# First unit's handling of the first batch and weight pair in the gate/up stage, with its step schedule

A Trainium2 kernel in Tile, reviewed for correctness before it was run.

## The reference

~~~python
import numpy as np
import jax
import jax.numpy as jnp
def _softmax(x, axis=-1):
    return jax.nn.softmax(x, axis=axis)
def _gelu(x):
    return jax.nn.gelu(x, approximate=True)
def _silu(x):
    return jax.nn.silu(x)
def _sigmoid(x):
    return jax.nn.sigmoid(x)
def _layernorm(x, axis=-1, eps=1e-05):
    m = jnp.mean(x, axis=axis, keepdims=True)
    v = jnp.var(x, axis=axis, keepdims=True)
    return (x - m) / jnp.sqrt(v + eps)
def _scatter_add(tgt, idx, src, axis=0):
    return tgt.at[idx].add(src)
def _segment_sum(src, seg, n):
    return jax.ops.segment_sum(src, seg, n)
kernel_name = 'mk_cond_resid_d1_seqx_r4_d36b50'
def setup_inputs(seed: int=0):
    np.random.seed(seed)
    _w = jnp.asarray
    def _rec_inputs():
        import jax
        import jax.numpy as jnp
        _rk = jax.random.key(seed)
        x = -0.0005207 + 1.001 * jax.random.normal(jax.random.fold_in(_rk, 1), (8, 512, 256), jnp.float32)
        _lenS = 512 - jax.random.randint(jax.random.fold_in(_rk, 7), (8,), 0, max(1, 512 // 4) + 1, jnp.int32)
        _lenS2 = 512 - jax.random.randint(jax.random.fold_in(_rk, 8), (8,), 0, max(1, 512 // 4) + 1, jnp.int32)
        fside_Bx8_0 = jax.random.uniform(jax.random.fold_in(_rk, 11), (8, 8), jnp.float32, 0.0, 0.556406)
        condB_sharedgateprob = jax.random.uniform(jax.random.fold_in(_rk, 12), (8,), jnp.float32, 0.0, 0.794948)
        return (x, fside_Bx8_0, condB_sharedgateprob)
    x, fside_Bx8_0, condB_sharedgateprob = _rec_inputs()
    def _L0_cond_setup():
        import jax, jax.numpy as jnp
        import numpy as np
        E, B, S, D, F = (8, 2, 256, 256, 1024)
        key = jax.random.key(seed)
        ks = jax.random.split(key, 9)
        sc_d = 1.0 / np.sqrt(D)
        sc_f = 1.0 / np.sqrt(F)
        hidden_states = jax.random.normal(ks[0], (B, S, D), dtype=jnp.float32)
        gating_probs = jax.nn.softmax(jax.random.normal(ks[1], (B, E), dtype=jnp.float32), axis=-1)
        shared_gate_prob = jax.nn.sigmoid(jax.random.normal(ks[2], (B, 1), dtype=jnp.float32))
        Wg = jax.random.normal(ks[3], (E, D, F), dtype=jnp.float32) * sc_d
        Wu = jax.random.normal(ks[4], (E, D, F), dtype=jnp.float32) * sc_d
        Wd = jax.random.normal(ks[5], (E, F, D), dtype=jnp.float32) * sc_f
        Sg = jax.random.normal(ks[6], (D, F), dtype=jnp.float32) * sc_d
        Su = jax.random.normal(ks[7], (D, F), dtype=jnp.float32) * sc_d
        Sd = jax.random.normal(ks[8], (F, D), dtype=jnp.float32) * sc_f
        return {'hidden_states': hidden_states, 'gating_probs': gating_probs, 'shared_gate_prob': shared_gate_prob, 'Wg': Wg, 'Wu': Wu, 'Wd': Wd, 'Sg': Sg, 'Su': Su, 'Sd': Sd}
    _L0_cond_all = _L0_cond_setup()
    _L0_cond_in = {k: v for k, v in _L0_cond_all.items() if k in ('Wg', 'Wu', 'Wd', 'Sg', 'Su', 'Sd')}
    del _L0_cond_all
    return {'x': x, 'fside_Bx8_0': fside_Bx8_0, 'condB_sharedgateprob': condB_sharedgateprob, 'L0_cond_Wg': _L0_cond_in['Wg'], 'L0_cond_Wu': _L0_cond_in['Wu'], 'L0_cond_Wd': _L0_cond_in['Wd'], 'L0_cond_Sg': _L0_cond_in['Sg'], 'L0_cond_Su': _L0_cond_in['Su'], 'L0_cond_Sd': _L0_cond_in['Sd']}
def reference(x, fside_Bx8_0, condB_sharedgateprob, L0_cond_Wg, L0_cond_Wu, L0_cond_Wd, L0_cond_Sg, L0_cond_Su, L0_cond_Sd):
    import jax
    import jax.numpy as jnp
    def _L0_cond_ref(hidden_states, gating_probs, shared_gate_prob, Wg, Wu, Wd, Sg, Su, Sd):
        import jax, jax.numpy as jnp
        import numpy as np
        E, B, S, D, F = (8, 2, 256, 256, 1024)
        h = hidden_states
        g = jnp.einsum('bsd,edf->ebsf', h, Wg)
        u = jnp.einsum('bsd,edf->ebsf', h, Wu)
        expert_outs = jnp.einsum('ebsf,efd->ebsd', jax.nn.silu(g) * u, Wd)
        expert_output = jnp.einsum('be,ebsd->bsd', gating_probs, expert_outs)
        shared = jnp.einsum('bsf,fd->bsd', jax.nn.silu(h @ Sg) * (h @ Su), Sd)
        sg = shared_gate_prob[:, :, None]
        return (1.0 - sg) * expert_output + sg * shared
    x = x + _L0_cond_ref(x, fside_Bx8_0, condB_sharedgateprob[:, None], L0_cond_Wg, L0_cond_Wu, L0_cond_Wd, L0_cond_Sg, L0_cond_Su, L0_cond_Sd)
    return x
~~~

## The kernel before

This version passed the check below.

~~~python
from contextlib import ExitStack
import concourse.bass as bass
import concourse.tile as tile
from concourse import mybir
from concourse.bass import ts
from concourse.masks import make_identity
from concourse._compat import with_exitstack
F32 = mybir.dt.float32
AF = mybir.ActivationFunctionType
ALU = mybir.AluOpType
PSUM = bass.MemoryType.PSUM
@with_exitstack
def kernel_body(
    ctx: ExitStack,
    tc: tile.TileContext,
    x: bass.AP,
    gates: bass.AP,
    shared_gate: bass.AP,
    Wg: bass.AP,
    Wu: bass.AP,
    Wd: bass.AP,
    Sg: bass.AP,
    Su: bass.AP,
    Sd: bass.AP,
    out: bass.AP,
):
    nc = tc.nc
    B, S, D = x.shape
    E, _, F = Wg.shape
    P = 128
    NT = S // P
    NE = E + 1
    NI = 4
    GRP = F // (NI * P)
    NH = B // NI
    CI = (0.0, 1.0, -1.0, 2.0)
    PAIRS = ((1, 0), (0, 2), (3, 0), (1, 2), (3, 1), (3, 2))
    STARRED = 3
    OWN = (0, 1, 2, 3)
    const = ctx.enter_context(tc.tile_pool(name="const", bufs=1))
    wpool = ctx.enter_context(tc.tile_pool(name="w", bufs=5))
    atpool = ctx.enter_context(tc.tile_pool(name="at", bufs=3))
    upool = ctx.enter_context(tc.tile_pool(name="u", bufs=3))
    xpool = ctx.enter_context(tc.tile_pool(name="xp", bufs=4))
    vpool = ctx.enter_context(tc.tile_pool(name="v", bufs=3))
    bpool = ctx.enter_context(tc.tile_pool(name="b", bufs=2))
    ppool = ctx.enter_context(tc.tile_pool(name="p", bufs=6))
    ddpool = ctx.enter_context(tc.tile_pool(name="dd", bufs=8))
    hpool = ctx.enter_context(tc.tile_pool(name="h", bufs=11))
    sumpool = ctx.enter_context(tc.tile_pool(name="sum", bufs=8))
    tpool = ctx.enter_context(tc.tile_pool(name="t", bufs=2))
    apool = ctx.enter_context(tc.tile_pool(name="ap", bufs=1))
    zpool = ctx.enter_context(tc.tile_pool(name="z", bufs=6))
    spool = ctx.enter_context(tc.tile_pool(name="s", bufs=4))
    dpool = ctx.enter_context(tc.tile_pool(name="d", bufs=2))
    iopool = ctx.enter_context(tc.tile_pool(name="io", bufs=2))
    dram = ctx.enter_context(
        tc.tile_pool(name="dram", bufs=1, space=bass.MemoryType.DRAM)
    )
    ps_g = ctx.enter_context(tc.tile_pool(name="ps_g", bufs=3, space=PSUM))
    ps_o = ctx.enter_context(tc.tile_pool(name="ps_o", bufs=1, space=PSUM))
    ident = const.tile([P, P], F32, name="ident")
    make_identity(nc, ident)
    gp = nc.gpsimd
    ve = nc.vector
    def weights(e):
        return (Wg[e], Wu[e], Wd[e]) if e < E else (Sg, Su, Sd)
    coef = const.tile([P, NE, B], F32, name="coef")
    gt = const.tile([P, B, E], F32, name="gt")
    sgt = const.tile([P, B], F32, name="sgt")
    def load_gates():
        nc.scalar.dma_start(
            gt.rearrange("p b e -> p (b e)"),
            gates.rearrange("b e -> (b e)").partition_broadcast(P),
        )
        nc.scalar.dma_start(sgt, shared_gate.partition_broadcast(P))
    def make_coef():
        rest = const.tile([P, B], F32, name="rest")
        gp.tensor_scalar(rest, sgt, -1.0, 1.0, ALU.mult, ALU.add)
        for e in range(E):
            gp.tensor_tensor(coef[:, e, :], gt[:, :, e], rest, ALU.mult)
        gp.tensor_copy(coef[:, E, :], sgt)
    scratch = {}
    back = {}
    xhub = {}
    xdram = {}
    turned = [False, False]
    po_next = [0]
    held = [False, False]
    def new_po(name, turns=False):
        k = po_next[0]
        if held[k]:
            k = 1 - k
        if not turns:
            po_next[0] = 1 - k
        return ps_o.tile([P, S], F32, tag=f"po{k}", name=name), k
    def turn(bank, blocks):
        for t, block in enumerate(blocks):
            nc.tensor.transpose(bank[:, ts(t, P)], block, ident)
    def load_rows(pool, tag, b):
        rows = []
        for c in range(2):
            if pool is not iopool:
                t = pool.tile([P, 2, D], F32, tag=tag, name=f"xin{b}_{c}")
            elif c == 0:
                both = pool.tile([P, NT, D], F32, tag=tag, name=f"xin{b}")
            if pool is iopool:
                t = both[:, 2 * c : 2 * c + 2]
            nc.sync.dma_start(
                t, x[b].rearrange("(p t) d -> p t d", t=NT)[:, 2 * c : 2 * c + 2, :]
            )
            rows.append(t)
        return rows
    def squares(a, b, q):
        return a[b].rearrange("s (k q d) -> q s k d", k=2, d=32)[q]
    def load_turned(to, b):
        at = x[b].rearrange("(c r t) d -> r t c d", r=32, t=NT)
        for k in (1, 0):
            for q in range(4):
                nc.sync.dma_start(
                    to[k][ts(q, 32)].rearrange("r (t c d) -> r t c d", t=NT, d=32),
                    at[:, :, :, ts(4 * k + q, 32)],
                )
    def first_products(u, rows):
        xt = xhub[0, 0] = xpool.tile([P, 2, S], F32, tag="x", name="x0_0")
        banks = []
        for k in range(2):
            pt, n = new_po(f"ptx0_0_{k}")
            turned[n] = True
            banks.append(pt)
        for m in range(2):
            u.bank[0, 0, m] = new_bank(u, m, "c00")
        def half(t, c):
            return t.rearrange("d (l t h) -> d l t h", l=4, h=32)[:, :, 2 * c : 2 * c + 2]
        def bring(c, k):
            at = banks[k].rearrange("d (l t h) -> d t h l", l=4, h=32)
            for t in range(2):
                nc.tensor.transpose(at[:, 2 * c + t], rows[c][:, t, ts(k, P)], ident)
            (nc.scalar.copy if k else ve.tensor_copy)(half(xt[:, k], c), half(banks[k], c))
        def product(c, m):
            nc.tensor.matmul(
                half(u.bank[0, 0, m], c), u.raw[0][:, m, 0], half(xt[:, 0], c),
                start=c == 0, stop=True, skip_group_check=True,
            )
        bring(0, 0)
        bring(0, 1)
        product(0, 0)
        bring(1, 0)
        product(0, 1)
        bring(1, 1)
        product(1, 0)
        product(1, 1)
    def turn_x(h, rows):
        for i in range(1, NI):
            xt = xpool.tile([P, 2, S], F32, tag="x", name=f"x{h}_{i}")
            for n_, k in enumerate((1, 0)):
                pt, n = new_po(f"ptx{h}_{i}_{k}")
                at = pt.rearrange("d (l t h) -> d t h l", l=4, h=32)
                for t in range(NT):
                    nc.tensor.transpose(at[:, t], rows[i][t // 2][:, t % 2, ts(k, P)], ident)
                turned[n] = True
                if k == 1:
                    nc.scalar.copy(xt[:, 1], pt)
                else:
                    ve.scalar_tensor_tensor(
                        xt[:, 0], xt[:, 1], -CI[i], pt, ALU.mult, ALU.add
                    )
                if n_ == 1:
                    xhub[h, i] = xt
                yield
    def prepare(h):
        def tile_of(name):
            return iopool.tile([P, 2, S], F32, tag="io", name=f"{name}{h}")
        for i in range(NI):
            to = xdram[h, i] = dram.tile([P, 2, S], F32, tag=f"xd{h}_{i}", name=f"xd{h}_{i}")
            rows = [
                zpool.tile([P, S], F32, tag="z", name=f"xin{i}_{k}_{h}") for k in range(2)
            ]
            load_turned(rows, NI * h + i)
            yield
            yield
            both = tile_of(f"xt{i}_")
            for k in (1, 0):
                ve.transpose(both[:, k], rows[k])
                if k == 0 and CI[i] != 0.0:
                    ve.scalar_tensor_tensor(
                        both[:, 0], both[:, 1], -CI[i], both[:, 0], ALU.mult, ALU.add
                    )
                yield
            yield
            for k in (1, 0):
                nc.sync.dma_start(to[:, k], both[:, k])
            yield
        for p, (i, j) in enumerate(PAIRS):
            d = CI[i] - CI[j]
            to = dram.tile([P, 3, S], F32, tag=f"xs{h}_{p}", name=f"xs{h}_{p}")
            at = {}
            for n in (i, j):
                at[n] = tile_of(f"f{p}_{n}_")
                nc.sync.dma_start(at[n], xdram[h, n])
            yield
            yield
            v, B_i, B_j = at[i][:, 0], at[i][:, 1], at[j][:, 1]
            gp.tensor_tensor(v, v, at[j][:, 0], ALU.subtract)
            if d != 1.0:
                gp.tensor_scalar(v, v, 1.0 / d, 0.0, ALU.mult, ALU.add)
            yield
            gp.tensor_tensor(B_j, v, B_j, ALU.add)
            yield
            gp.tensor_tensor(B_i, v, B_i, ALU.add)
            yield
            yield
            yield
            for k, made in enumerate((v, B_j, B_i)):
                nc.sync.dma_start(to[:, k], made)
            scratch[h, p] = to
            yield
    def load_x(h, i):
        xhub[h, i] = xpool.tile([P, 2, S], F32, tag="x", name=f"x{h}_{i}")
        nc.sync.dma_start(xhub[h, i], xdram[h, i])
    def x_difference(u, p):
        i, j = PAIRS[p]
        v = vpool.tile([P, S], F32, tag="v", name=f"v{u.name}_{p}")
        if (u.h, p) not in scratch:
            d = CI[i] - CI[j]
            ve.tensor_sub(v, xhub[u.h, i][:, 0], xhub[u.h, j][:, 0])
            if d != 1.0:
                nc.scalar.mul(v, v, 1.0 / d)
        else:
            nc.sync.dma_start(v, scratch[u.h, p][:, 0])
        u.V[p] = v
    def x_sums(u, p):
        i, j = PAIRS[p]
        v = u.V[p]
        b = bpool.tile([P, 2, S], F32, tag="b", name=f"b{u.name}_{p}")
        if (u.h, p) not in scratch:
            ve.tensor_add(b[:, 0], v, xhub[u.h, j][:, 1])
            gp.tensor_tensor(b[:, 1], v, xhub[u.h, i][:, 1], ALU.add)
            scratch[u.h, p] = dram.tile(
                [P, 3, S], F32, tag=f"xs{u.h}_{p}", name=f"xs{u.h}_{p}"
            )
            u.store.append((scratch[u.h, p], v, b))
        else:
            nc.sync.dma_start(b, scratch[u.h, p][:, 1:3])
        u.VB[p] = b
    def store_forms(u):
        for to, v, b in u.store:
            nc.sync.dma_start(to[:, 0], v)
            nc.sync.dma_start(to[:, 1:3], b)
        u.store = []
    def touch_banks():
        banks = [
            pool.tile([P, S], F32, tag=tag, name=f"touch{tag}{k}")
            for pool, tag, n in ((ps_g, "g0", 3), (ps_g, "g1", 3), (ps_o, "po0", 1), (ps_o, "po1", 1))
            for k in range(n)
        ]
        zero = zpool.tile([P, 2 * S], mybir.dt.bfloat16, tag="z", name="zero")[:, :S]
        ve.memset(zero, 0.0)
        warm = const.tile([P, 1], F32, name="warm")
        nc.scalar.activation(warm, ident[:, 0:1], AF.Silu)
        for bank in banks:
            nc.tensor.matmul(bank, zero[:, 0:P], zero, start=True, stop=True)
    class Unit:
        pass
    units = []
    for h in range(NH):
        for e in range(NE):
            for g in range(GRP):
                u = Unit()
                u.n, u.h, u.e, u.g = len(units), h, e, g
                u.opens = e == 0 and g == 0
                u.closes = e == NE - 1 and g == GRP - 1
                u.name = f"{h}_{e}_{g}"
                u.raw, u.at, u.U, u.W, u.V, u.VB = {}, {}, {}, {}, {}, {}
                u.Ps, u.Ds, u.f, u.bank, u.h_ = {}, {}, {}, {}, {}
                u.sg, u.rows, u.cols, u.X, u.store = {}, {}, {}, {}, []
                u.sums = []
                u.ad, u.Ud, u.Wd = {}, {}, {}
                units.append(u)
    def load_w(u, i, queue=nc.sync):
        if i not in u.raw:
            u.raw[i] = wpool.tile([P, 2, 2, P], F32, tag="w", name=f"w{u.name}_{i}")
        t = u.raw[i]
        for m in range(2):
            queue.dma_start(
                t[:, m],
                weights(u.e)[m][:, ts(NI * u.g + i, P)].rearrange(
                    "(k p) f -> p k f", p=P
                ),
            )
    def make_at(u, i):
        raw = u.raw[i]
        if CI[i] == 0.0:
            u.at[i] = raw[:, :, 1]
            return
        t = atpool.tile([P, 2, P], F32, tag="at", name=f"at{u.name}_{i}")
        at_of(t, CI[i], raw[:, :, 0], raw[:, :, 1])
        u.at[i] = t
    def at_of(t, c, a, A):
        if c == -1.0:
            gp.tensor_tensor(t, A, a, ALU.subtract)
        else:
            gp.tensor_tensor(t, a, A, ALU.add)
            if c == 2.0:
                gp.tensor_tensor(t, t, a, ALU.add)
    def w_difference(u, p):
        i, j = PAIRS[p]
        U = upool.tile([P, 2, P], F32, tag="u", name=f"u{u.name}_{p}")
        gp.tensor_tensor(U, u.at[i], u.at[j], ALU.subtract)
        u.U[p] = U
    def w_sums(u, p):
        i, j = PAIRS[p]
        d = CI[i] - CI[j]
        W = bpool.tile([P, 2, 2, P], F32, tag="wb", name=f"wb{u.name}_{p}")
        a = [u.raw[k][:, :, 0] for k in (i, j)]
        if d != 1.0:
            for r in range(2):
                nc.scalar.mul(W[:, r], a[r], d)
                a[r] = W[:, r]
        gp.tensor_tensor(W[:, 0], u.U[p], a[0], ALU.subtract)
        gp.tensor_tensor(W[:, 1], a[1], u.U[p], ALU.subtract)
        u.W[p] = W
    def load_d(u):
        t = dpool.tile([P, NI, D], F32, tag="wd", name=f"wd{u.name}")
        r0 = NI * u.g * P
        nc.sync.dma_start(
            t, weights(u.e)[2][r0 : r0 + NI * P].rearrange("(c p) d -> p c d", p=P)
        )
        u.raw_d = t
    def make_ad(u):
        a, A = u.raw_d[:, :, 0:P], u.raw_d[:, :, P : 2 * P]
        t = dpool.tile([P, NI - 1, P], F32, tag="ad", name=f"ad{u.name}")
        for i in range(NI):
            u.ad[i] = A[:, i]
            if CI[i] != 0.0:
                u.ad[i] = t[:, i - 1]
                at_of(u.ad[i], CI[i], a[:, i], A[:, i])
        u.a2 = dpool.tile([P, NI, P], F32, tag="a2", name=f"a2{u.name}", bufs=1)
        gp.tensor_scalar(u.a2, a, 2.0, 0.0, ALU.mult, ALU.add)
    def d_forms(u, p):
        i, j = PAIRS[p]
        lo, hi = min(i, j), max(i, j)
        U = upool.tile([P, P], F32, tag="ud", name=f"ud{u.name}_{p}", bufs=6)
        gp.tensor_tensor(U, u.ad[i], u.ad[j], ALU.subtract)
        W = upool.tile([P, 2, P], F32, tag="wd", name=f"wd{u.name}_{p}", bufs=6)
        at, d = U.unsqueeze(1).to_broadcast([P, 2, P]), CI[i] - CI[j]
        for c, a in ((2.0, u.a2), (1.0, u.raw_d)):
            if d >= c:
                gp.tensor_tensor(W, at, a[:, lo : hi + 1 : hi - lo, 0:P], ALU.subtract)
                at, d = W, d - c
        u.Ud[p] = U
        u.Wd[p] = {lo: W[:, 0], hi: W[:, 1]}
    def new_bank(u, m, name, spare=False):
        if spare and u.n == 0:
            turned[m] = False
            return ps_o.tile([P, S], F32, tag=f"po{m}", name=f"{name}{m}_{u.name}")
        return ps_g.tile([P, S], F32, tag=f"g{m}", name=f"{name}{m}_{u.name}")
    def finish(u, m, i, j, bank):
        if m == 0:
            s = spool.tile([P, S], F32, tag="sg", name=f"sg{i}{j}_{u.name}")
            nc.scalar.activation(s, bank, AF.Silu)
            u.sg[i, j] = s
        else:
            b = NI * u.h + j
            t = hpool.tile([P, S], F32, tag="h", name=f"h{i}{j}_{u.name}")
            ve.scalar_tensor_tensor(
                t, u.sg[i, j], coef[:, u.e, b : b + 1], bank, ALU.mult, ALU.mult
            )
            u.h_[i, j] = t
    def P_step(u, i, m):
        if (i, i, m) not in u.bank:
            bank = u.bank[i, i, m] = new_bank(u, m, f"c{i}{i}", i == 3)
            nc.tensor.matmul(
                bank, u.raw[i][:, m, 0], xhub[u.h, i][:, 0], start=True, stop=True
            )
        bank = u.bank[i, i, m]
        if i < 3:
            t = ppool.tile([P, S], F32, tag="p", name=f"P{i}{m}_{u.name}")
            nc.scalar.copy(t, bank)
            u.Ps[i, m] = t
        for p, (k, j) in enumerate(PAIRS):
            if max(k, j) == i:
                o = u.Ps[min(k, j), m]
                t = o
                if i < 3:
                    t = zpool.tile([P, S], F32, tag="z", name=f"f{k}{j}{m}_{u.name}")
                if k == i:
                    ve.tensor_sub(t, o, bank)
                else:
                    ve.tensor_sub(t, bank, o)
                u.f[p, m] = t
    def Q_step(u, i, m):
        bank = u.bank[i, i, m]
        nc.tensor.matmul(
            bank, u.at[i][:, m], xhub[u.h, i][:, 1],
            start=False, stop=True, skip_group_check=True,
        )
        t = ddpool.tile([P, S], F32, tag="dd", name=f"D{i}{m}_{u.name}")
        u.Ds[i, m] = t
        if u.n == 0 and m == 1:
            nc.scalar.copy(t, bank)
        finish(u, m, i, i, bank)
        if u.n or m == 0:
            nc.scalar.copy(t, bank)
    def seed(u, p):
        i, j = PAIRS[p]
        for m in range(2):
            u.bank[j, i, m] = new_bank(u, m, f"c{j}{i}")
            nc.scalar.copy(u.bank[j, i, m], u.f[p, m])
    def R1_step(u, p, m):
        i, j = PAIRS[p]
        bank = u.bank[j, i, m]
        nc.tensor.matmul(
            bank, u.U[p][:, m], u.V[p], start=False, stop=True, skip_group_check=True
        )
        other = new_bank(u, m, f"c{i}{j}")
        u.bank[i, j, m] = other
        ve.tensor_sub(other, u.Ds[j, m], bank)
    def R_step(u, p, m, r):
        i, j = PAIRS[p] if r == 0 else PAIRS[p][::-1]
        bank = u.bank[i, j, m]
        nc.tensor.matmul(
            bank, u.W[p][:, r, m], u.VB[p][:, r],
            start=False, stop=True, skip_group_check=True,
        )
        if r == 1:
            ve.tensor_add(bank, bank, u.Ds[j, m])
        finish(u, m, i, j, bank)
    def h_sums(u, p):
        i, j = PAIRS[p]
        if not starred(u, p):
            return
        u.X[p] = tpool.tile([P, S], F32, tag="t", name=f"X{p}_{u.name}")
        ve.tensor_sub(u.X[p], u.h_[j, i], u.h_[i, j])
        for k, l in ((i, j), (j, i)):
            for which, n in (("rows", k), ("cols", l)):
                u.sums.append((which, n, (k, l)))
    def add_sum(u):
        which, n, at = u.sums.pop(0)
        sums = getattr(u, which)
        first = n not in sums
        if first:
            sums[n] = sumpool.tile([P, S], F32, tag="sum", name=f"{which}{n}_{u.name}")
        gp.tensor_tensor(sums[n], u.h_[n, n] if first else sums[n], u.h_[at], ALU.add)
    def flush_sums(u, which, n):
        while any(w == which and k == n for w, k, _ in u.sums):
            add_sum(u)
    def starred(u, p):
        return u.n + 1 < len(units) or p < STARRED
    def closes(u, p):
        return ending(u) and starred(u, p) or u.n + 2 == len(units) and p >= STARRED
    def ending(u):
        return u.closes and u.h + 1 == NH
    kept = {}
    def keep(u, acc, *keys):
        for key in keys:
            if key in acc:
                kept[key] = dram.tile(
                    [P, S], F32, tag=f"kept{key[0]}{key[1]}", name=f"kept{key[0]}{key[1]}"
                )
                nc.sync.dma_start(kept[key], acc[key])
    def down(u, acc):
        opened = u.closes and u.h + 1 < NH
        def tile_of(key):
            acc[key] = apool.tile(
                [P, S], F32, tag=f"acc{key[0]}{key[1]}", name=f"acc{key[0]}{key[1]}_{u.h}"
            )
            return acc[key]
        def put(key, bank, s):
            if key not in acc:
                if s == 1.0:
                    nc.scalar.copy(tile_of(key), bank)
                else:
                    nc.scalar.mul(tile_of(key), bank, s)
            elif s == 1.0:
                ve.tensor_add(acc[key], bank, acc[key])
            elif s == -1.0:
                ve.tensor_sub(acc[key], acc[key], bank)
            else:
                ve.scalar_tensor_tensor(acc[key], bank, s, acc[key], ALU.mult, ALU.add)
        def seeded(key, w, b):
            po, k = new_po(f"{key[0]}{key[1]}_{u.name}")
            full = key in acc and not turned[k]
            turned[k] = False
            if full:
                nc.scalar.copy(po, acc[key])
            nc.tensor.matmul(
                po, w, b, start=not full, stop=True, skip_group_check=full
            )
            return po, full
        def carried(key, w, b):
            po, full = seeded(key, w, b)
            if full:
                nc.scalar.copy(acc[key], po)
            else:
                put(key, po, 1.0)
            return po if full else acc[key]
        def single(key, w, b):
            po, k = new_po(f"{key[0]}{key[1]}_{u.name}")
            turned[k] = False
            nc.tensor.matmul(po, w, b, start=True, stop=True)
            return po, k
        late = []
        def close_late():
            while late:
                p, i, j, d = late.pop(0)
                V = acc["V", p]
                if d == 1.0:
                    gp.tensor_tensor(acc["b", i], acc["b", i], V, ALU.add)
                    gp.tensor_tensor(acc["b", j], acc["b", j], V, ALU.subtract)
                else:
                    put(("b", i), V, 1.0 / d)
                    put(("b", j), V, -1.0 / d)
        def pair(p):
            i, j = PAIRS[p]
            d = CI[i] - CI[j]
            A, k = single(("r", p), u.Wd[p][i], u.h_[i, j])
            put(("B", j), A, 1.0)
            held[k] = True
            close_late()
            yield
            args = u.Wd[p][j], u.h_[j, i]
            if p in OWN and not closes(u, p):
                carried(("S", p), *args)
            else:
                if p in OWN:
                    o, full = seeded(("S", p), *args)
                    if not full:
                        ve.tensor_add(o, o, acc["S", p])
                else:
                    o, _ = single(("s", p), *args)
                put(("B", i), o, -1.0)
                put(("V", p), o, -1.0)
            yield
            nc.tensor.matmul(
                A, u.Ud[p], u.X[p], start=False, stop=True, skip_group_check=True
            )
            put(("V", p), A, 1.0)
            if closes(u, p):
                late.append((p, i, j, d))
            held[k] = False
            po_next[0] = 1 - k
            if opened:
                keep(u, acc, ("V", p), ("S", p))
            yield
        if u.n + 1 < len(units):
            order = (0, 1, 2, 3, 4, "p0", "q0", 5, "q1", "p1", "q2", "p2", "q3", "p3")
        else:
            order = (0, 1, 2, "q1", "q2", "p1", "q0", "p2", "q3", "p0", "p3")
        done = {}
        for what in order:
            if isinstance(what, int):
                yield from pair(what)
                continue
            close_late()
            i = int(what[1])
            if what[0] == "p":
                flush_sums(u, "rows", i)
                done[what] = carried(("b", i), u.raw_d[:, i, 0:P], u.rows[i])
            else:
                flush_sums(u, "cols", i)
                po, _ = single(("q", i), u.ad[i], u.cols[i])
                put(("B", i), po, 1.0)
                done[what] = po
            if opened:
                keep(u, acc, ("b" if what[0] == "p" else "B", i))
            if ending(u) and f"p{i}" in done and f"q{i}" in done:
                if CI[i] != 0.0:
                    put(("B", i), done[f"p{i}"], -CI[i])
                for r in (0, 1):
                    ends[u.h, i, r] = acc["bB"[r], i]
            yield
    def load_back(h, i):
        if (h, i) not in back:
            xr = iopool.tile([P, S // 32, 2, 32], F32, tag="io", name=f"xr{h}_{i}")
            for q in range(4):
                nc.sync.dma_start(xr[ts(q, 32)], squares(x, NI * h + i, q))
            back[h, i] = xr
        return back[h, i]
    def turn_back(h, i, r):
        b = NI * h + i
        block = ends.pop((h, i, r))
        pt, n = new_po(f"pto{b}_{r}")
        turned[n] = True
        turn(pt, [block[:, ts(t, P)] for t in range(NT)])
        pt = pt.rearrange("p (t d) -> p t d", t=NT)
        for c, xr in enumerate(last_rows[i]):
            part = xr[:, :, ts(r, P)]
            ve.tensor_add(part, pt[:, 2 * c : 2 * c + 2], part)
    def close_rows(h):
        def pair_of(name):
            return iopool.tile([P, 2, S], F32, tag="io", name=f"{name}_{h}")
        for i in range(NI):
            y = pair_of(f"y{i}")
            for r in range(2):
                nc.sync.dma_start(y[:, r], kept["bB"[r], i])
            yield
            for p, (k, j) in enumerate(PAIRS):
                if i not in (k, j):
                    continue
                s = (1.0 if i == k else -1.0) / (CI[k] - CI[j])
                vs = pair_of(f"vs{i}_{p}")
                nc.sync.dma_start(vs[:, 0], kept["V", p])
                if p in OWN:
                    nc.sync.dma_start(vs[:, 1], kept["S", p])
                yield
                yield
                if p in OWN:
                    ve.tensor_sub(vs[:, 0], vs[:, 0], vs[:, 1])
                    if i == k:
                        ve.tensor_sub(y[:, 1], y[:, 1], vs[:, 1])
                    yield
                ve.scalar_tensor_tensor(y[:, 0], vs[:, 0], s, y[:, 0], ALU.mult, ALU.add)
                yield
            if CI[i] != 0.0:
                ve.scalar_tensor_tensor(
                    y[:, 1], y[:, 0], -CI[i], y[:, 1], ALU.mult, ALU.add
                )
            xr = load_back(h, i)
            yield
            yield
            for r in range(2):
                t = zpool.tile([P, S], F32, tag="z", name=f"to{i}_{r}_{h}")
                ve.transpose(t, y[:, r])
                ve.tensor_add(
                    xr[:, :, r], t.rearrange("p (c d) -> p c d", d=32), xr[:, :, r]
                )
                yield
            for q in range(4):
                nc.sync.dma_start(squares(out, NI * h + i, q), xr[ts(q, 32)])
            yield
    last_rows = {}
    tails = {}
    def tail_banks(j, pools):
        tails[j] = [
            pool.tile([P, 2, D], F32, tag=tag, name=f"tail{j}_{c}")
            for c, (pool, tag) in enumerate(pools)
        ]
    def tail(u, i, j, first):
        for t in range(NT):
            bank = tails[j][t // 2][:, t % 2]
            nc.tensor.matmul(
                bank, u.h_[i, j][:, ts(t, P)], u.raw_d[:, i],
                start=first and t % 2 == 0, stop=True, skip_group_check=True,
            )
    def store_rows(j):
        b = NI * (NH - 1) + j
        for c, xr in enumerate(last_rows[j]):
            for t in (0, 1) if j == NI - 1 and c == 1 else (slice(0, 2),):
                if j in tails:
                    ve.tensor_add(xr[:, t], tails[j][c][:, t], xr[:, t])
                at = out[b].rearrange("(p c t) d -> p c t d", c=2, t=2)[:, c]
                nc.sync.dma_start(at[:, t], xr[:, t])
    HUB_STEPS = [
        (what[0], int(what[1]), int(what[2]))
        for what in "Q00 Q01 P10 P11 P20 P21 Q10 Q11 Q20 Q21 P30 P31 R00 Q30 R01 Q31".split()
    ]
    def gate_up(u, nxt):
        def differences(p):
            x_difference(u, p)
            w_difference(u, p)
        def sums(p):
            x_sums(u, p)
            w_sums(u, p)
        for p, make in ((0, w_difference), (0, w_sums), (1, w_difference), (1, w_sums)):
            make(u, p)
        if u.n:
            make_at(u, 3)
        w_difference(u, 2)
        ahead = ((0, x_difference), (0, x_sums), (1, x_difference), (1, x_sums), (2, x_difference))
        if u.n:
            for p, make in ahead:
                make(u, p)
        step = 0
        for kind, i, m in HUB_STEPS:
            if (kind, i, m) == ("P", 3, 0) and u.n or (kind, i, m) == ("Q", 1, 0) and u.n == 0:
                seed(u, 0)
            if (kind, i, m) == ("P", 3, 0) and u.n == 0:
                seed(u, 1)
            if kind == "Q":
                Q_step(u, i, m)
            elif kind == "P":
                P_step(u, i, m)
                if u.n == 0 and m == 1 and i in (1, 3):
                    for p, make in ahead[:2] if i == 1 else ahead[2:]:
                        make(u, p)
            else:
                R1_step(u, 0, m)
            step += 1
            if step == 2 and u.n:
                make_ad(u)
            if step in (3, 5, 7, 9, 11, 13) and u.n:
                d_forms(u, (step - 3) // 2)
            yield
        if u.n == 0:
            make_ad(u)
            for p in range(len(PAIRS)):
                d_forms(u, p)
        for p in range(len(PAIRS)):
            last = p + 1 == len(PAIRS)
            if p + 3 < len(PAIRS):
                differences(p + 3)
            if nxt is not None:
                if p >= 2:
                    load_w(nxt, p - 2)
                    if p < 5:
                        make_at(nxt, p - 2)
            store_forms(u)
            if p == 5 and nxt is not None:
                load_d(nxt)
            if not last and u.n:
                seed(u, p + 1)
            for m in range(2):
                if not last:
                    R1_step(u, p + 1, m)
                elif nxt is not None:
                    P_step(nxt, 0, m)
                yield
                for r in range(2):
                    R_step(u, p, m, r)
                    if m == 1 and r == 1:
                        h_sums(u, p)
                        if u.n == 0 and p + 2 < len(PAIRS):
                            seed(u, p + 2)
                        if p + 2 < len(PAIRS):
                            sums(p + 2)
                    yield
    HUB = "GGD" * 8
    BLOCK = "GGDGGDGGD"
    ORDER = HUB + BLOCK * 6
    FIRST = "TGGTGGTGG" + "G" * 16 + BLOCK * 5
    LAST = (
        HUB + BLOCK * 4 + "GDGDGDGDGDGD" + "GDGDBGBXGBBGBBGBB" + "SXXXXXSSS"
    )
    ENDS = [(1, 0), (1, 1), (2, 0), (2, 1), (0, 0), (0, 1), (3, 0), (3, 1)]
    TAILS = [
        (1, 3, ((ps_g, "g0"), (ps_g, "g1"))),
        (1, 2, ((ps_g, "g0"), (ps_g, "g0"))),
        (2, 1, ((ps_o, "po0"), (ps_o, "po1"))),
        (3, 1, None),
        (3, 2, None),
        (2, 3, None),
    ]
    STORES = [0, 1, 2, 3]
    TAKE = 22
    ends = {}
    AHEAD_AT = (8, 11, 14, 17, 20)
    CLOSE_AT = (5, 8, 11, 14, 17, 20, 23)
    HAND = {mybir.EngineType.PE, mybir.EngineType.Pool}
    by_hand = ExitStack()
    by_hand.enter_context(
        tc.manual_schedule(engines=HAND | {mybir.EngineType.Activation})
    )
    load_w(units[0], 0, nc.scalar)
    load_gates()
    touch_banks()
    loaded = []
    for i in range(NI):
        loaded.append(load_rows(hpool, "h", i))
        if i:
            load_w(units[0], i)
    turning = turn_x(0, loaded)
    first_products(units[0], loaded[0])
    for m in range(2):
        P_step(units[0], 0, m)
    load_d(units[0])
    make_coef()
    for i in range(NI):
        make_at(units[0], i)
    behind, acc, ahead, closing = iter(()), {}, prepare(1), close_rows(0)
    for u in units:
        final = u.closes
        nxt = units[u.n + 1] if u.n + 1 < len(units) else None
        g = gate_up(u, nxt)
        nG = nD = 0
        for what in FIRST if u.n == 0 else LAST if nxt is None else ORDER:
            if what == "G":
                if nG == TAKE:
                    for _ in behind:
                        pass
                    if u.opens:
                        acc = {}
                    behind = down(u, acc)
                if final and nxt is not None and nG in (18, 21, 24, 27):
                    load_x(u.h + 1, (nG - 18) // 3)
                if nxt is None and nG == 40:
                    for i in range(NI):
                        last_rows[i] = load_rows(
                            *((zpool, "z") if i < 3 else (iopool, "io")), NI * u.h + i
                        )
                if nG > TAKE and nG % 2 == 0 or nxt is None:
                    for _ in range(2 if nxt is None else 1):
                        if u.sums:
                            add_sum(u)
                for _ in range(2 if u.n and units[u.n - 1].opens else 1):
                    if nG < TAKE and u.n and units[u.n - 1].sums:
                        add_sum(units[u.n - 1])
                next(g)
                nG += 1
            elif what == "T":
                for _ in range(2):
                    next(turning, None)
            elif what == "B":
                turn_back(u.h, *ENDS.pop(0))
            elif what == "X":
                i, j, pools = TAILS.pop(0)
                if pools:
                    tail_banks(j, pools)
                tail(u, i, j, bool(pools))
            elif what == "S":
                store_rows(STORES.pop(0))
            else:
                next(behind, None)
                nD += 1
                if u.n >= 2 and nD in AHEAD_AT:
                    next(ahead, None)
                if u.h and u.n % (NE * GRP) >= 2 and nD in CLOSE_AT and nxt is not None:
                    next(closing, None)
        for _ in g:
            pass
        if u.closes:
            for _ in ahead:
                pass
        if u.n + 2 == len(units):
            for _ in closing:
                pass
        if u.n == 0:
            by_hand.close()
            by_hand.enter_context(tc.manual_schedule(engines=HAND))
        for _ in turning:
            pass
    by_hand.close()
_INS = [
    "x",
    "fside_Bx8_0",
    "condB_sharedgateprob",
    "L0_cond_Wg",
    "L0_cond_Wu",
    "L0_cond_Wd",
    "L0_cond_Sg",
    "L0_cond_Su",
    "L0_cond_Sd",
]
_OUTS = [((8, 512, 256), "float32")]
def kernel(**inputs):
    import numpy as _np
    import concourse.bacc as _bacc
    import concourse.tile as _tile
    from concourse import mybir as _mybir
    from concourse.bass_utils import run_bass_kernel_spmd as _run
    nc = _bacc.Bacc("TRN2", target_bir_lowering=False, num_devices=1)
    arrays, args = {}, []
    for name in _INS:
        a = _np.ascontiguousarray(inputs[name])
        arrays[f"in_{name}_dram"] = a
        args.append(nc.dram_tensor(f"in_{name}_dram", a.shape, _mybir.dt.from_np(a.dtype), kind="ExternalInput").ap())
    for i, (shape, dtype) in enumerate(_OUTS):
        dt = _mybir.dt.from_np(_np.dtype(dtype))
        args.append(nc.dram_tensor(f"out_{i}_dram", shape, dt, kind="ExternalOutput").ap())
    with _tile.TileContext(nc) as tc:
        kernel_body(tc, *args)
    r = _run(nc, [arrays], core_ids=[0])
    got = tuple(r.results[0][f"out_{i}_dram"] for i in range(len(_OUTS)))
    return got[0]
~~~

## The change

In the first unit, the pair (1, 0) no longer goes through the shared-difference form. Each of its two cross products is built in one PSUM bank from two ordinary matmuls, so the start of the kernel does not wait for the pair's x differences, weight differences, sums and seeds. One extra weight form, `A + CI[j]*a`, is made on Pool for the product that needs it. The x forms of that pair are first made and stored by the second unit. The first unit's step string grows by two to match the two added yields.

~~~diff
--- before.py
+++ after.py
@@ -378,9 +378,9 @@
             t = ppool.tile([P, S], F32, tag="p", name=f"P{i}{m}_{u.name}")
             nc.scalar.copy(t, bank)
             u.Ps[i, m] = t
         for p, (k, j) in enumerate(PAIRS):
-            if max(k, j) == i:
+            if max(k, j) == i and not plain(u, p):
                 o = u.Ps[min(k, j), m]
                 t = o
                 if i < 3:
                     t = zpool.tile([P, S], F32, tag="z", name=f"f{k}{j}{m}_{u.name}")
@@ -402,14 +402,41 @@
         finish(u, m, i, i, bank)
         if u.n or m == 0:
             nc.scalar.copy(t, bank)
     def seed(u, p):
+        if plain(u, p):
+            return
         i, j = PAIRS[p]
         for m in range(2):
             u.bank[j, i, m] = new_bank(u, m, f"c{j}{i}")
             nc.scalar.copy(u.bank[j, i, m], u.f[p, m])
+    def plain(u, p):
+        return u.n == 0 and p == 0
+    def plain_weights(u, p):
+        u.T = {}
+        for i, j in (PAIRS[p], PAIRS[p][::-1]):
+            a, A = u.raw[i][:, :, 0], u.raw[i][:, :, 1]
+            u.T[i, j] = A
+            if CI[j] != 0.0:
+                u.T[i, j] = upool.tile([P, 2, P], F32, tag="u", name=f"t{u.name}_{i}{j}")
+                at_of(u.T[i, j], CI[j], a, A)
+    def plain_step(u, i, j, m, last):
+        if (i, j, m) not in u.bank:
+            u.bank[i, j, m] = new_bank(u, m, f"c{i}{j}")
+        bank = u.bank[i, j, m]
+        nc.tensor.matmul(
+            bank,
+            u.T[i, j][:, m] if last else u.raw[i][:, m, 0],
+            xhub[u.h, j][:, 1 if last else 0],
+            start=not last, stop=True, skip_group_check=last,
+        )
+        if last:
+            finish(u, m, i, j, bank)
     def R1_step(u, p, m):
         i, j = PAIRS[p]
+        if plain(u, p):
+            plain_step(u, j, i, m, False)
+            return
         bank = u.bank[j, i, m]
         nc.tensor.matmul(
             bank, u.U[p][:, m], u.V[p], start=False, stop=True, skip_group_check=True
         )
@@ -661,10 +688,13 @@
             w_difference(u, p)
         def sums(p):
             x_sums(u, p)
             w_sums(u, p)
+        if plain(u, 0):
+            plain_weights(u, 0)
         for p, make in ((0, w_difference), (0, w_sums), (1, w_difference), (1, w_sums)):
-            make(u, p)
+            if not plain(u, p):
+                make(u, p)
         if u.n:
             make_at(u, 3)
         w_difference(u, 2)
         ahead = ((0, x_difference), (0, x_sums), (1, x_difference), (1, x_sums), (2, x_difference))
@@ -682,9 +712,10 @@
             elif kind == "P":
                 P_step(u, i, m)
                 if u.n == 0 and m == 1 and i in (1, 3):
                     for p, make in ahead[:2] if i == 1 else ahead[2:]:
-                        make(u, p)
+                        if not plain(u, p):
+                            make(u, p)
             else:
                 R1_step(u, 0, m)
             step += 1
             if step == 2 and u.n:
@@ -716,9 +747,18 @@
                 elif nxt is not None:
                     P_step(nxt, 0, m)
                 yield
                 for r in range(2):
-                    R_step(u, p, m, r)
+                    if plain(u, p):
+                        i, j = PAIRS[p]
+                        if r == 0:
+                            plain_step(u, j, i, m, True)
+                        else:
+                            plain_step(u, i, j, m, False)
+                            yield
+                            plain_step(u, i, j, m, True)
+                    else:
+                        R_step(u, p, m, r)
                     if m == 1 and r == 1:
                         h_sums(u, p)
                         if u.n == 0 and p + 2 < len(PAIRS):
                             seed(u, p + 2)
@@ -727,9 +767,9 @@
                     yield
     HUB = "GGD" * 8
     BLOCK = "GGDGGDGGD"
     ORDER = HUB + BLOCK * 6
-    FIRST = "TGGTGGTGG" + "G" * 16 + BLOCK * 5
+    FIRST = "TGGTGGTGG" + "G" * 18 + BLOCK * 5
     LAST = (
         HUB + BLOCK * 4 + "GDGDGDGDGDGD" + "GDGDBGBXGBBGBBGBB" + "SXXXXXSSS"
     )
     ENDS = [(1, 0), (1, 1), (2, 0), (2, 1), (0, 0), (0, 1), (3, 0), (3, 1)]
~~~

## The check

The check is the build for the chip, then a run in the instruction-level simulator with its race detector on. The run must end, and the outputs must be finite and agree with the reference within bounds. The ways it can end:

A. it passes
B. a data race: two accesses to the same memory (SBUF, PSUM or DRAM) that nothing orders, a PSUM bank conflict among them
C. a semaphore race: a wait that different increments can meet, or an increment or clear that is not ordered with a wait and can change what the wait sees
D. deadlock or hang: instructions wait on each other for ever, whether the build finds the cycle, the simulator stops, or the run times out
E. NaN or inf turns up in an output or on the way
F. wrong values: finite, but they differ from the reference by more than the check allows
G. a read of memory that was never written or still holds another tile's data, or an access out of bounds
H. the build refuses the kernel: no space, an operand or instruction that the hardware rules do not allow, or a check of the builder such as low-precision accumulation
I. the chip stops the program with an error

## The review, before the run

**Algebra.** `turn_x` leaves `x0 - CI*B` in `[:, 0]` for i of 1 to 3, with the sign folded into `-CI[i]`. Tile 1 therefore holds `x0 - 1*B`, and tile 0 is untouched because `CI[0]` is 0. The true product is `a_i·x0 + A_i·B`, which equals `a_i·(x0 - CI[j]B) + (A_i + CI[j]a_i)·B`. `plain_step` issues exactly these two matmuls. `T[1,0]` is the raw `A_1`, and `T[0,1]` is `a_0 + A_0` by `at_of` with c = 1. This is the form that `Q_step` already uses for i = j.

**PSUM flags.** The first matmul has `start=True` over all 512 columns. The second has `start=False` into the same bank, and no other matmul touches that bank in between. The written bits are set, so it accumulates. This is the P/Q pattern.

**Bank slots (three each of g0 and g1).**
- Before R00, the c00, c11 and c22 banks are freed by the Q steps, and `seed(u, 1)` takes one for c20.
- R00 takes the second for c01. `R1_step(u, 1, m)` then lets DVE write c02 into the third.
- The new c10 must wait for c01 to be read: by Silu on ACT for m = 0, by the DVE multiply for m = 1. Both readers stand earlier in the code and need nothing from c10.
- c02 precedes c10 in tag order and depends only on c20 and `Ds[2, m]`.
- `seed(u, 2)` then takes c10's freed bank. From p = 1 the occupancy is as before.

**upool "u", three slots.** T01, U1 and U2 fill the tag. U3 comes from `differences(p + 3)` at p = 0, on the hand-ordered Pool. It now waits for matmuls that stand later in the code: `R1_step(u, 1, 1)` if U1's slot is taken, or the last T01 read at m = 1, r = 0. Before, U0 was already finished there.
- PE needs only U1, V1, T01, seeds and free banks to reach those matmuls. All of Pool's part is issued before U3.
- ACT's earlier work at that point is V3's scaling. V3 has a fresh slot, since only V1 and V2 came before it.
- There is no cycle provided hand order holds per engine. One common order over PE and Pool would break this. It is the place that deserves the least trust.

**Skipped forms.** `f[0, m]`, `U[0]`, `V[0]`, `W[0]` and `VB[0]` are absent in unit 0. Their users are `seed`, `R1_step`, `R_step`, `w_sums` and `x_sums`, and each is skipped or replaced for p = 0. `Ps` and `Ds` are still made. For its pairs `down` uses `Wd`, `Ud`, `h_` and `X`, and none of the absent forms.

**Scratch.** Unit 0 never sets `scratch[0, 0]`. Unit 1 sees it missing, computes v and b from the live `xhub` tiles, and stores both parts in `store_forms`. Unit 2 reads them back. In unit 1, V3's load may wait for V0's store, which is issued later in the code. Both are on sync, which is not hand-ordered, so the store can go first. The Pool half of b waits only for unit 0 slots with earlier readers.

**Step counts.** The generator now yields 16 + 8 + 5·6 = 54 times. `FIRST` has 6 + 18 + 30 = 54 G. `down` starts at nG = 22, but its first D comes at nG = 26, after both pair-0 products are finished at nG = 23. D `pair(p)` begins at 26 + 6p, and pair p is done by 24 + 6p.

**Sums and h tiles.** The first `add_sum` at nG = 24 finds four entries. Unit 0 now emits 15 sums instead of 14, so h slots are released no later. The order h01, h10 is swapped within one pair only.

**Other pools.** wb, b, v and z hold one pair less. `sg` has four slots, and sg00 and sg11 are free in time. Shapes, dtypes and operand views match existing calls. Numerics improve slightly, as a product replaces a difference form.

Chances: A 82, B 2, C 1, D 8, E 1, F 3, G 1, H 1, I 1.
Forecast: A

## The result

The version passed the check. It also gave the right result on a Trainium2 chip.

## An earlier try

An earlier version of this change deadlocked:

~~~text
DeadlockException: Deadlock detected!
Tile w0_0_1_1_553 (needed by I-554, InstDMACopy from kernel.py::285) is waiting for a slot of tag 'w' of pool 'w' (bufs=5); all of that tag's slots are held by w0_0_0_0_124, w0_0_0_1_157, w0_0_0_2_164, w0_0_0_3_171, w0_0_1_0_499.
Tile wd0_1_0_1134 (needed by I-1135, InstDMACopy from kernel.py::326) is waiting for a slot of tag 'wd' of pool 'd' (bufs=2); all of that tag's slots are held by wd0_0_0_199, wd0_0_1_655.
Tile u0_0_0_3_393 (needed by I-394, InstTensorTensor from kernel.py::309) is waiting for a slot of tag 'u' of pool 'u' (bufs=3); all of that tag's slots are held by t0_0_0_01_232, u0_0_0_1_234, u0_0_0_2_239.
Tile v0_0_0_4_436 (needed by I-437, InstTensorTensor from kernel.py::226) is waiting for a slot of tag 'v' of pool 'v' (bufs=3); all of that tag's slots are held by v0_0_0_1_335, v0_0_0_2_341, v0_0_0_3_390.
Tile c100_0_0_0_400 (needed by I-401, InstMatmult from kernel.py::426) is waiting for a slot of tag 'g0' of pool 'ps_g' (bufs=3); all of that tag's slots are held by c010_0_0_0_344, c020_0_0_0_398, c200_0_0_0_321.
[cut]
~~~

From that version to this one:

~~~diff
--- before.py
+++ after.py
@@ -751,11 +751,11 @@
                     if plain(u, p):
                         i, j = PAIRS[p]
                         if r == 0:
+                            plain_step(u, j, i, m, True)
+                        else:
                             plain_step(u, i, j, m, False)
                             yield
                             plain_step(u, i, j, m, True)
-                        else:
-                            plain_step(u, j, i, m, True)
                     else:
                         R_step(u, p, m, r)
                     if m == 1 and r == 1:
~~~

## Which parts matter

Each of these was run through the same check:

- the change without its part at lines 382 to 382 (from `if max(k, j) == i:`) of the kernel before: passed the check

## Why

**What the two versions decide.** The only difference from the deadlocked try is which product moves first in pair 0. The earlier try opened c10 with `plain_step(u, i, j, m, False)` and closed c01 afterwards with `plain_step(u, j, i, m, True)`.

Place the g0 banks of unit 0 for m = 0 in code order. `seed(u, 1)` takes c20, then hub step R00 takes c01, then `R1_step(u, 1, 0)` takes c02. These are the three slots of the tag, and the tool text lists exactly them as holders: `c200_0_0_0_321`, `c010_0_0_0_344`, `c020_0_0_0_398`. The fourth bank, `c100_0_0_0_400`, is the waiter.

In the earlier try, each of the three holders could be released only after a matmul that came later on PE. c01 needed its second product, and c20 and c02 needed the R steps of pair 1. PE runs in hand order, so c10's first matmul blocked the very work that would have freed its slot.

In this version, `plain_step(u, j, i, m, True)` stands at r = 0. It finishes c01, and `finish` reads the bank before c10 is opened at r = 1. One slot is then free in time. For m = 1, the same order holds on g1.

**The other waiters in that text are downstream.** U3 (`u0_0_0_3_393`) is created in `differences(p + 3)`, before c10 in code. It waits for t01, U1 or U2. The first of these to be released is U1, after `R1_step(u, 1, 1)`, which PE could not reach. The new version has the same three holders and the same early U3, and it builds. The u tag was therefore not by itself the cause. It also shows that Pool may wait at U3 while PE goes on to matmuls later in the code. V4 stands behind V1 to V3, of which V1 is read by that same `R1_step(u, 1, 1)`, and the w and wd loads wait for tiles of units 0 and 1.

**Numbers.** `start=not last` makes the first matmul overwrite and the second add, in a bank that no other matmul touches between. A `start=True` on the second would have dropped the first product: by the Trainium skill's PSUM page, the bits are cleared and the output overwritten. That slip was not run. `turn_x` stores `x - CI[i]*B`, and `plain_weights` adds `CI[j]` times `a`. The two cancel because both use the column index j.

**Skipped forms.** Pair 0 of unit 0 has no U, V, W or VB, and each use is gated by `plain`. Unit 1 finds `scratch` missing and makes and stores the x forms itself. Its V3 load precedes V0's store in code. Unit 0 of the kernel before had the same shape: V3 took a slot behind V0, and `store_forms` came after. That kernel passed.

**The part left out.** Without `and not plain(u, p)` in `P_step`, the kernel still passed. The `f[0, m]` tiles are then written and never read. That line saves DVE work and z slots; it is not what makes the version hold.

**Schedule.** The generator yields 16 + 8 + 30 = 54 times, and `FIRST` has 54 G. Pair p is emitted by step 24 + 6p, and its `down` step starts after 26 + 6p for pairs 0 to 4; pair 5 follows during the next unit.

**Not settled.** With `"G" * 16` the start would be 24 + 6p, which still follows the emission, and `for _ in g` would drain the rest. Whether that version passes was not run. The other gates were also not left out one by one.

## On a chip

The run on a Trainium2 chip gave the right result, so the simulator pass and the chip agree here. Neither result shown says how much time the change saves. The Trainium skill's PSUM page says that a slip in the accumulate flags gives wrong numbers and no error on the chip, so the comparison with the reference carries that weight.

## The review in hindsight

The review was right. The deciding step is in its bank count: "The new c10 must wait for c01 to be read", with both readers "earlier in the code" and needing "nothing from c10". That is exactly what the earlier try lacked, and the tool text names the same three banks as holders.

Its least trusted place, U3 in the three-slot u tag, was also counted correctly. The earlier try lists t01, U1 and U2 as the holders. That wait exists in the passing version too and resolves through later PE work. The condition the review attached, that hand order holds per engine, is borne out by the pass. No real flaw shows.

## What to carry to other kernels

When a change opens a new PSUM bank in a full tag, list the holders in code order and find the instruction that frees each one. If each freeing instruction is, or must wait for, one that comes after the new tile's first write on the same hand-ordered engine, the build deadlocks; here, closing one product before opening the next freed a slot in time. In a deadlock listing with many waiters, compare it with a nearby version that builds: a wait that both versions share is not by itself the cause.
